# A change to a kernel

A Trainium2 kernel in raw Bass. Each change is traced through the code before it is run; then its result is given, and at the end why.

## The inputs

The reference program's inputs, by name, type and shape:

~~~text
x: float32 [12500, 256]
src: int32 [200000]
dst: int32 [200000]
L0_gnn_eps: float32 [1]
L0_gnn_W1: float32 [256, 512]
L0_gnn_b1: float32 [512]
L0_gnn_W2: float32 [512, 256]
L0_gnn_b2: float32 [256]
L0_gnn_gamma: float32 [256]
L0_gnn_beta: float32 [256]
L0_ffn_gate_w: float32 [256, 8]
L0_ffn_gate_b: float32 [8]
L0_ffn_w1: float32 [8, 256, 1024]
L0_ffn_b1: float32 [8, 1024]
L0_ffn_w2: float32 [8, 1024, 256]
L0_ffn_b2: float32 [8, 256]
~~~

## The kernel

This version passes the check below. Parts that the changes do not touch are left out, as marked.

~~~python
from contextlib import ExitStack
import numpy as np
import concourse.bass as bass
from concourse import mybir
ALU = mybir.AluOpType
ACT = mybir.ActivationFunctionType
AX = mybir.AxisListType
RMAX = bass.bass_isa.ReduceOp.max
F32 = mybir.dt.float32
F16 = mybir.dt.float16
I32 = mybir.dt.int32
U32 = mybir.dt.uint32
U8 = mybir.dt.uint8
P = 128
N = 12500
D = 256
NE = 200000
NX = 8
F = 1024
CAP = -(-5 * N // (4 * NX))
DK = D // P
# ... lines 22 to 24 left out
QT = 4
QN = QT * P
NQ = -(-N // QN)
NB = NQ * QT
ET = -(-NE // P)
EFULL = NE // P
ETAIL = NE - EFULL * P
GT = 8
RG = 4
NG = -(-ET // (GT * RG)) * RG
EP = NG * GT
PAD_DST = NB * P - QN + 255
SLOTS = QN * -(-CAP // QN)
SG = SLOTS // QN
ROW = D + 12
R5 = 5
X_SCALE, W_SCALE, MID_SCALE = 2.0 ** 10, 2.0 ** 8, 2.0 ** 4
# ... lines 42 to 44 left out
assert NQ % R5 == 0 and NG % RG == 0 and D == 2 * P and PAD_DST >= N
def walk(engine, stages, count, ring):
# ... lines 47 to 52 left out
    with engine.Fori(1, count // ring - 1) as it:
        for j in range(ring):
            for stage, lag in stages:
                stage(it * ring + j - lag, (j - lag) % ring, it if j >= lag else it - 1)
    for s in range(count - ring, count + max(lag for _, lag in stages)):
        step(s)
def wait_count(engine, sem, value, register, step=1):
    if isinstance(value, int):
        engine.wait_ge(sem, value)
    else:
        engine.wait_ge(sem, register)
        engine.reg_add(register, register, step)
def counter(engine, name, start):
    register = engine.alloc_register(name)
    engine.reg_mov(register, start)
    return register
def at(q, n=1):
    return bass.ds(q * n, n)
def kernel_program(nc, x, src, dst, src_tail, dst_tail, eps, W1, b1, W2, b2, gamma, beta, gate_w, gate_b,
                   w1, xb1, w2, xb2, out):
    table = nc.dram_tensor("table", (NB * P, 2 * D), F16, kind="Internal").ap()
    buf = nc.dram_tensor("slot_rows", (NX * SLOTS, ROW), F32, kind="Internal").ap()
    with ExitStack() as whole:
        def keep(name, shape, dt):
            return whole.enter_context(nc.sbuf_tensor(name, shape, dt))
# ... lines 78 to 80 left out
        with ExitStack() as gnn:
            def hold(name, shape, dt):
                return gnn.enter_context(nc.sbuf_tensor(name, shape, dt))
            nodes = hold("nodes", [P, NQ, QT * D], F32)
            src_all = hold("src_all", [P, EP], I32)
            dst_all = hold("dst_all", [P, EP], F32)
            ctl = hold("ctl", [P, NG], I32)
            base = hold("base", [P, NB], F32)
            iota = hold("iota", [P, P], F16)
            stats = hold("stats", [P, DK, NQ * 6], F32)
            W1s = hold("W1s", [P, DK, H1], F32)
            W2s = hold("W2s", [P, H1C, D], F32)
            b1s = hold("b1s", [P, H1C], F32)
            b2s = hold("b2s", [P, DK], F32)
            gam = hold("gam", [P, DK], F32)
            bet = hold("bet", [P, DK], F32)
            stage_norm(nc, x, src, dst, src_tail, dst_tail, eps, W1, b1, W2, b2, gamma, beta, table,
                       ident, onesf, epsc, nodes, src_all, dst_all, ctl, base, iota, W1s, W2s, b1s, b2s, gam, bet)
            stage_edges(nc, table, buf, ident, nodes, src_all, dst_all, ctl, base, iota, stats, W1s, W2s, b1s, b2s)
            stage_route(nc, x, gate_w, gate_b, buf, out, ident, onesf, epsc, nodes, stats, gam, bet)
        stage_experts(nc, buf, w1, xb1, w2, xb2, out, ident)
def stage_norm(nc, x, src, dst, src_tail, dst_tail, eps, W1, b1, W2, b2, gamma, beta, table,
               ident, onesf, epsc, nodes, src_all, dst_all, ctl, base, iota, W1s, W2s, b1s, b2s, gam, bet):
    with ExitStack() as ctx:
        def sb(name, shape, dt):
            return ctx.enter_context(nc.sbuf_tensor(name, shape, dt))
        def sem(name):
            return ctx.enter_context(nc.semaphore(name))
        xin = sb("n_xin", [P, R5, QT, D], F32)
        pair = sb("n_pair", [P, R5, QT, 2 * D], F16)
# ... lines 111 to 119 left out
        ext = sb("n_ext", [P, 2, NG], F32)
        low_of = sb("n_low_of", [P, NG], F32)
        allx = sb("n_allx", [P, 2, NG], F32)
        blki = sb("n_blki", [P, 2, NG], I32)
        blks = sb("n_blks", [P, 2, NG], I32)
        sfx = sb("n_sfx", [P, 2, NG + 128], F32)
        sfi = sb("n_sfi", [P, NG], I32)
        sfs = sb("n_sfs", [P, NG], I32)
        packed = sb("n_packed", [P, 2, NG], F32)
        s_x = [sem(f"n_x{j}") for j in range(R5)]
        s_tab = [sem(f"n_tab{j}") for j in range(R5)]
        s_pad, s_src, s_dst, s_w, s_eps = sem("n_pad"), sem("n_src"), sem("n_dst"), sem("n_w"), sem("n_eps_in")
        s_self, s_epsc, s_const, s_id = sem("n_self"), sem("n_epsc"), sem("n_const"), sem("n_id")
        s_stat, s_var, s_std, s_rst, s_xn = sem("n_stat"), sem("n_var"), sem("n_std"), sem("n_rst"), sem("n_xn")
        s_hi, s_term, s_lo = sem("n_hi"), sem("n_term"), sem("n_lo")
        s_ext, s_all, s_rng = sem("n_ext_s"), sem("n_all"), sem("n_rng")
        with nc.Block() as block:
            @block.sync
            def _(sp):
                def load(q, j, rnd):
# ... lines 140 to 142 left out
                    if isinstance(q, int) and q == NQ - 1:
                        sp.dma_start(xin[:, j, 0, :], x[q * QN:q * QN + P, :]).then_inc(s_x[j], 16)
                        sp.dma_start(xin[0:N - q * QN - P, j, 1, :], x[q * QN + P:N, :]).then_inc(s_x[j], 16)
                    else:
                        sp.dma_start(xin[:, j, :, :],
                                     x[at(q, QN), :].rearrange("(t p) d -> p t d", p=P)).then_inc(s_x[j], 16)
                def store(q, j, rnd):
                    sp.wait_ge(s_lo, q + 1)
                    sp.dma_start(table[at(q, QN), :].rearrange("(t p) d -> p t d", p=P),
# ... lines 152 to 160 left out
                sp.dma_start(src_all[:, 0:EFULL], src).then_inc(s_src, 16)
                sp.dma_start(src_all[0:ETAIL, EFULL:EFULL + 1], src_tail).then_inc(s_src, 16)
                with sp.Fori(1, NQ // R5 - 1) as it:
                    for j in range(R5):
                        store(it * R5 + j - R5, j, it - 1)
                        load(it * R5 + j, j, it)
# ... lines 167 to 175 left out
            def _(pool):
                nc.gpsimd.memset(src_all[:, EFULL:EP], 0).then_inc(s_pad, 1)
                nc.gpsimd.memset(dsti[:, EFULL:EP], PAD_DST).then_inc(s_pad, 1)
                nc.gpsimd.memset(epsl[:, :], EPS / X_SCALE**2).then_inc(s_epsc, 1)
# ... lines 180 to 189 left out
                def term(q, j, rnd):
                    wait_count(pool, s_xn, q + 1, normed)
                    nc.gpsimd.tensor_tensor(nodes[:, at(q), :].rearrange("p a b -> p (a b)"),
# ... lines 193 to 200 left out
                normed = counter(pool, "n_normed", R5 + 1)
# ... lines 202 to 206 left out
            def _(act):
                act.dma_start(W1s[:, :, :], W1.rearrange("(k p) f -> p k f", p=P)).then_inc(s_w, 16)
                act.dma_start(W2s[:, :, :], W2.rearrange("(k p) f -> p k f", p=P)).then_inc(s_w, 16)
# ... lines 210 to 212 left out
                def std(q, j, rnd):
                    act.wait_ge(s_var, q + 1)
                    nc.scalar.activation(sd[:, j, :], mv[:, j, :, 1], ACT.Sqrt, scale=1.0 / X_SCALE**2,
# ... lines 216 to 230 left out
            def _(dve):
                dve.wait_ge(s_eps, 16)
                nc.vector.tensor_scalar(selfs[:, :], epsb[:, :], 1.0, 1.0 / X_SCALE, ALU.add,
                                        ALU.mult).then_inc(s_self, 1)
                stat_seen = counter(dve, "n_stat_seen", R5 + 1)
# ... lines 236 to 252 left out
                                                   in1=rsl[:, j, :], op0=ALU.mult, op1=ALU.mult).then_inc(s_rst, 1)
                def low(q, j, rnd):
                    dve.wait_ge(s_hi, q + 1)
                    nc.vector.tensor_tensor(pair[:, j, :, D:2 * D], xin[:, j, :, :], pair[:, j, :, 0:D],
                                            ALU.subtract).then_inc(s_lo, 1)
                def ranges(q, j, rnd):
                    if not isinstance(q, int):
                        return
                    if q == 3:
                        dve.wait_ge(s_dst, 32)
                        nc.vector.tensor_copy(dst_all[:, :], dsti[:, :]).then_inc(s_rng, 1)
                        dve.wait_ge(s_rng, 1)
                        by_group = dst_all[:, :].rearrange("p (g t) -> p g t", t=GT)
                        nc.vector.tensor_reduce(low_of[:, :], by_group, AX.X, ALU.min).then_inc(s_ext, 1)
                        nc.vector.tensor_reduce(ext[:, 1, :], by_group, AX.X, ALU.max).then_inc(s_ext, 1)
                        dve.wait_ge(s_ext, 2)
                        nc.vector.tensor_scalar(ext[:, 0, :], low_of[:, :], -1.0, None, ALU.mult).then_inc(s_ext, 1)
                    if q == NQ - R5:
                        link = [1]
                        def then(ins):
                            link[0] += 1
                            ins.then_inc(s_rng, 1)
                            dve.wait_ge(s_rng, link[0])
                        dve.wait_ge(s_all, 1)
                        nc.vector.tensor_scalar(blki[:, 0, :], allx[:, 0, :], -1.0, None, ALU.mult).then_inc(s_rng, 1)
                        nc.vector.tensor_copy(blki[:, 1, :], allx[:, 1, :]).then_inc(s_rng, 1)
                        link[0] += 2
                        dve.wait_ge(s_rng, link[0])
                        then(nc.vector.tensor_scalar(blks[:, :, :], blki[:, :, :], 7, None, ALU.arith_shift_right))
                        then(nc.vector.memset(sfx[:, :, :], float(NB)))
                        then(nc.vector.tensor_copy(sfx[:, 0, 0:NG - 1], blks[:, 0, 1:NG]))
                        for k in range(8):
                            then(nc.vector.tensor_tensor(sfx[:, (k + 1) % 2, 0:NG], sfx[:, k % 2, 0:NG],
                                                         sfx[:, k % 2, 1 << k:(1 << k) + NG], ALU.min))
                        then(nc.vector.tensor_copy(sfi[:, :], sfx[:, 0, 0:NG]))
                        then(nc.vector.tensor_scalar(sfs[:, :], sfi[:, :], 2, None, ALU.arith_shift_right))
                        then(nc.vector.tensor_scalar(packed[:, 0, :], blks[:, 1, :], 128.0, 128.0, ALU.mult, ALU.add))
                        then(nc.vector.scalar_tensor_tensor(out=packed[:, 1, :], in0=sfs[:, :], scalar=16384.0,
                                                            in1=packed[:, 0, :], op0=ALU.mult, op1=ALU.add))
                        nc.vector.tensor_tensor(ctl[:, :], packed[:, 1, :], blks[:, 0, :], ALU.add)
                walk(dve, [(stat, 0), (norm, 1), (low, 2), (ranges, 0)], NQ, R5)
def stage_edges(nc, table, buf, ident, nodes, src_all, dst_all, ctl, base, iota, stats, W1s, W2s, b1s, b2s):
    with ExitStack() as ctx:
        def sb(name, shape, dt):
            return ctx.enter_context(nc.sbuf_tensor(name, shape, dt))
        def psum(name, shape, dt):
# ... lines 299 to 318 stand in the diff
            sem("e_hrow_s"), sem("e_turn"), sem("e_hT_s"), sem("e_up_s"), sem("e_mid_s"), sem("e_down_s"),
            sem("e_h2"))
        blocks_of = nodes[:, :, :].rearrange("p q (t d) -> p (q t) d", d=D)
# ... lines 322 to 347 stand in the diff
                                bass.IndirectOffsetOnAxis(ap=idx[:, r, t:t + 1], axis=0)).then_inc(s_got[r], 16)
            @block.tensor
            def _(pe):
                turn = pe.alloc_register("turn")
                done = pe.alloc_register("done")
                pe.reg_mov(turn, 1)
                made = pe.alloc_register("made")
                pe.reg_mov(done, 0)
                pe.reg_mov(made, 0)
                pe.sem_inc(s_free, RG)
                pe.sem_inc(s_turn, 1)
                def transposes(q):
                    pe.wait_ge(s_hrow, q + 1)
                    for k in range(DK):
                        for t in range(QT):
                            ins = nc.tensor.transpose(turned[:, k, t * P:(t + 1) * P],
                                                      hrow[:, t, k * P:(k + 1) * P], ident[:, :])
                    ins.then_inc(s_turn, 1)
                def products(q):
                    pe.wait_ge(s_hT, q + 1)
                    for c in range(H1C):
                        if c >= 2:
                            pe.wait_ge(s_mid, q * H1C + c - 1)
                        for k in range(DK):
                            ins = nc.tensor.matmul(up[:, c % 2, :], W1s[:, k, c * P:(c + 1) * P], hT[:, k, :],
                                                   start=(k == 0), stop=(k == DK - 1))
                        ins.then_inc(s_up, 1)
                    pe.wait_ge(s_mid, q * H1C + H1C)
                    for c in range(DK):
                        for k in range(H1C):
                            ins = nc.tensor.matmul(down[:, c, :], W2s[:, k, c * P:(c + 1) * P], mid[:, k, :],
                                                   start=(k == 0), stop=(k == H1C - 1))
                    ins.then_inc(s_down, 1)
                def quad(number):
                    return nc.s_assert_within(number, 0, NQ - 1,
                                              skip_runtime_bounds_check_because="stage_norm packs it")
                with pe.Fori(0, NG // RG) as it:
                    for r in range(RG):
                        word = pe.value_load(ctl[0:1, at(it * RG + r)], min_val=0, max_val=1 << 20)
                        first = pe.snap(word % 128)
                        end = pe.snap((word // 128) % 128)
# ... lines 389 to 406 stand in the diff
                                with pe.If(number > 0):
                                    products(quad(pe.snap(made)))
                                    pe.reg_add(made, made, 1)
                                transposes(quad(number))
                        pe.reg_mov(done, whole)
                products(NQ - 1)
            @block.scalar
            def _(act):
                def mlp(q):
                    act.wait_ge(s_turn, q + 2)
                    nc.scalar.activation(hT[:, :, :], turned[:, :, :], ACT.Identity).then_inc(s_hT, 1)
                    for c in range(H1C):
                        act.wait_ge(s_up, q * H1C + c + 1)
                        nc.scalar.activation(mid[:, c, :], up[:, c % 2, :], ACT.Relu,
                                             bias=b1s[:, c:c + 1]).then_inc(s_mid, 1)
                    act.wait_ge(s_down, q + 1)
                    for c in range(DK):
                        nc.scalar.activation(
                            nodes[:, at(q), c * QN:(c + 1) * QN].rearrange("p a b -> p (a b)"), down[:, c, :],
                            ACT.Identity, bias=b2s[:, c:c + 1]).then_inc(s_h2, 1)
                with act.Fori(0, NQ) as q:
                    mlp(q)
            @block.vector
            def _(dve):
# ... lines 431 to 449 stand in the diff
                    for c in range(DK):
                        nc.vector.bn_stats(stats[:, c, at(q, 6)], nodes[:, at(q), c * QN:c * QN + width].rearrange(
                            "p a b -> p (a b)"))
                def quad(number):
                    return nc.s_assert_within(number, 0, NQ - 1,
                                              skip_runtime_bounds_check_because="stage_norm packs it")
                def block_no(register):
                    return at(nc.s_assert_within(dve.snap(register), 0, NB - 1,
                                                 skip_runtime_bounds_check_because="stage_norm packs it"))
                with dve.Fori(0, NG // RG) as it:
                    for r in range(RG):
                        word = dve.value_load(ctl[0:1, at(it * RG + r)], min_val=0, max_val=1 << 20)
                        first = dve.snap(word % 128)
# ... lines 463 to 489 stand in the diff
                                nc.vector.tensor_scalar(hrow[:, :, :].rearrange("p t d -> p (t d)"),
                                                        nodes[:, at(q), :].rearrange("p a b -> p (a b)"),
                                                        1.0, None, ALU.mult).then_inc(s_hrow, 1)
                                with dve.If(number > 1):
                                    batch_stats(quad(dve.snap(measured)))
                                    dve.reg_add(measured, measured, 1)
                            dve.wait_ge(s_flush, flushed)
                            dve.reg_add(flushed, flushed, 1)
                        dve.reg_mov(done, whole)
                batch_stats(NQ - 2)
                batch_stats(NQ - 1, N - (NQ - 1) * QN)
def stage_route(nc, x, gate_w, gate_b, buf, out, ident, onesf, epsc, nodes, stats, gam, bet):
    with ExitStack() as ctx:
        def sb(name, shape, dt):
            return ctx.enter_context(nc.sbuf_tensor(name, shape, dt))
        def psum(name, shape, dt):
            return ctx.enter_context(nc.psum_tensor(name, shape, dt))
        def sem(name):
            return ctx.enter_context(nc.semaphore(name))
        bnv = sb("r_bnv", [P, DK, 2], F32)
        bns = sb("r_bns", [P, DK], F32)
        bnr = sb("r_bnr", [P, DK], F32)
        scale = sb("r_scale", [P, DK], F32)
        ms = sb("r_ms", [P, DK], F32)
        shift = sb("r_shift", [P, DK], F32)
        gw = sb("r_gw", [P, DK, NX], F32)
        gb = sb("r_gb", [P, NX], F32)
        tri = sb("r_tri", [P, P], F32)
        rev = sb("r_rev", [P, NX], F32)
        node1 = sb("r_node1", [P, NB], F32)
        xin = sb("r_xin", [P, R5, QT, D], F32)
        row = sb("r_row", [P, R5, QT, ROW], F32)
        hbn = sb("r_hbn", [P, DK, QN], F32)
        xn = sb("r_xn", [P, QT, D], F32)
        xT = sb("r_xT", [P, DK, QN], F32)
        st = sb("r_st", [P, R5, QT, 6], F32)
        mv = sb("r_mv", [P, R5, QT, 2], F32)
        sd = sb("r_sd", [P, R5, QT], F32)
        lg = sb("r_lg", [P, QT, NX], F32)
        mx = sb("r_mx", [P, QT], F32)
        cand = sb("r_cand", [P, QT, NX], F32)
        best = sb("r_best", [P, QT], F32)
        hot = sb("r_hot", [P, QT, NX], F32)
        seen = sb("r_seen", [P, QT + 1, NX], F32)
        mine = sb("r_mine", [P, QT, NX], F32)
        pos = sb("r_pos", [P, QT], F32)
# ... lines 536 to 540 left out
        turned = psum("r_turned", [P, QT, D], F32)
        back = psum("r_back", [P, DK, QN], F32)
        logit = psum("r_logit", [P, QT, NX], F32)
        count = psum("r_count", [P, QT, NX], F32)
        s_gw, s_const, s_tri, s_rows, s_bn = sem("r_gw_s"), sem("r_const"), sem("r_tri_s"), sem("r_rows"), sem("r_bn")
        s_bnsd = sem("r_bnsd")
        s_x = [sem(f"r_x{j}") for j in range(R5)]
        s_out = [sem(f"r_out{j}") for j in range(R5)]
        s_scat = [sem(f"r_scat{j}") for j in range(R5)]
        s_hbn, s_turn, s_x2, s_var, s_std, s_rstd, s_xn, s_back, s_xT, s_logit = (
            sem("r_hbn_s"), sem("r_turn"), sem("r_x2_s"), sem("r_var"), sem("r_std"), sem("r_rstd"), sem("r_xn_s"),
            sem("r_back_s"), sem("r_xT_s"), sem("r_logit_s"))
        s_stat, s_hotv, s_hot, s_count, s_slotv, s_slot, s_node = (
            sem("r_stat"), sem("r_hotv"), sem("r_hot_s"), sem("r_count_s"), sem("r_slotv"), sem("r_slot_s"),
            sem("r_node_s"))
        with nc.Block() as block:
            @block.sync
            def _(sp):
                sp.dma_start(gw[:, :, :], gate_w.rearrange("(k p) e -> p k e", p=P)).then_inc(s_gw, 16)
                sp.dma_start(gb[:, :], gate_b.unsqueeze(0).broadcast_to((P, NX))).then_inc(s_gw, 16)
                def load(q, j, rnd):
                    if not (isinstance(rnd, int) and rnd == 0):
                        sp.wait_ge(s_x2, q - R5 + 1)
                    if isinstance(q, int) and q == NQ - 1:
                        sp.dma_start(xin[:, j, 0, :], x[q * QN:q * QN + P, :]).then_inc(s_x[j], 16)
                        sp.dma_start(xin[0:N - q * QN - P, j, 1, :], x[q * QN + P:N, :]).then_inc(s_x[j], 16)
                    else:
                        sp.dma_start(xin[:, j, :, :],
                                     x[at(q, QN), :].rearrange("(t p) d -> p t d", p=P)).then_inc(s_x[j], 16)
                def store(q, j, rnd):
                    sp.wait_ge(s_x2, q + 1)
                    if isinstance(q, int) and q == NQ - 1:
                        sp.dma_start(out[q * QN:q * QN + P, :], row[:, j, 0, 0:D]).then_inc(s_out[j], 16)
                        sp.dma_start(out[q * QN + P:N, :], row[0:N - q * QN - P, j, 1, 0:D]).then_inc(s_out[j], 16)
                    else:
                        sp.dma_start(out[at(q, QN), :].rearrange("(t p) d -> p t d", p=P),
                                     row[:, j, :, 0:D]).then_inc(s_out[j], 16)
# ... lines 578 to 581 left out
            def _(pool):
                ready = counter(pool, "r_ready", R5 + 1)
                nc.gpsimd.memset(row[:, :, :, D + 3:D + 4], 0.0).then_inc(s_rows, 1)
                nc.gpsimd.memset(seen[:, :, :], 0.0).then_inc(s_const, 1)
                nc.gpsimd.iota(rev[:, :], pattern=[[-1, NX]], base=NX, channel_multiplier=0,
# ... lines 587 to 591 left out
                bound = pool.to_reg(NX * SLOTS - 1)
                def scatter(q, j, rnd):
                    wait_count(pool, s_slot, q + 1, ready)
                    for t in range(QT):
                        pool.indirect_dma_start(
                            buf, bass.IndirectOffsetOnAxis(ap=slots[:, j, t:t + 1], axis=0), row[:, j, t, :], None,
# ... lines 598 to 603 left out
            def _(pe):
                def turn(q, j, rnd):
# ... lines 606 to 608 left out
                    for t in range(QT):
                        for k in range(DK):
# ... lines 611 to 613 left out
                def turn_back(q, j, rnd):
# ... lines 615 to 617 left out
                    for k in range(DK):
                        for t in range(QT):
                            ins = nc.tensor.transpose(back[:, k, t * P:(t + 1) * P],
                                                      xn[:, t, k * P:(k + 1) * P], ident[:, :])
                    ins.then_inc(s_back, 1)
                def gate(q, j, rnd):
# ... lines 624 to 626 left out
                    for t in range(QT):
                        for k in range(DK):
                            ins = nc.tensor.matmul(logit[:, t, :], xT[:, k, t * P:(t + 1) * P], gw[:, k, :],
                                                   start=(k == 0), stop=(k == DK - 1))
                    ins.then_inc(s_logit, 1)
                def counts(q, j, rnd):
# ... lines 633 to 635 left out
                    nc.tensor.matmul(count[:, :, :], tri[:, :], hot[:, :, :], start=True, stop=False)
# ... lines 637 to 640 left out
                walk(pe, [(counts, 4), (turn, 1), (gate, 3), (turn_back, 2)], NQ, R5)
            @block.scalar
            def _(act):
# ... lines 644 to 646 left out
                def norm(q, j, rnd):
                    if not (isinstance(q, int) and q == 0):
                        act.wait_ge(s_turn, q)
                    for k in range(DK):
                        ins = nc.scalar.activation(
                            hbn[:, k, :], nodes[:, at(q), k * QN:(k + 1) * QN].rearrange("p a b -> p (a b)"),
                            ACT.Identity, bias=shift[:, k:k + 1], scale=scale[:, k:k + 1])
                    ins.then_inc(s_hbn, 1)
                def rows(q, j, rnd):
# ... lines 656 to 658 left out
                    for t in range(QT):
                        ins = nc.scalar.activation(xn[:, t, :], row[:, j, t, 0:D], ACT.Identity,
                                                   bias=row[:, j, t, D + 1:D + 2], scale=row[:, j, t, D:D + 1])
# ... lines 662 to 665 left out
                def columns(q, j, rnd):
# ... lines 667 to 669 left out
                    nc.scalar.activation(xT[:, :, :], back[:, :, :], ACT.Identity).then_inc(s_xT, 1)
                walk(act, [(columns, 3), (rows, 2), (norm, 0), (std, 1)], NQ, R5)
            @block.vector
            def _(dve):
                for k in range(DK):
# ... lines 675 to 687 left out
                stat_seen = counter(dve, "r_stat_seen", R5)
                def add(q, j, rnd):
# ... lines 690 to 697 left out
                    nc.vector.tensor_tensor(row[:, j, :, 0:D], turned[:, :, :], xin[:, j, :, :],
                                            ALU.add).then_inc(s_x2, 1)
                    dve.wait_ge(s_x2, q + 1)
                    for t in range(QT):
                        ins = nc.vector.bn_stats(st[:, j, t, :], row[:, j, t, 0:D])
# ... lines 703 to 707 left out
                def norm(q, j, rnd):
                    dve.wait_ge(s_std, q + 1)
                    nc.vector.reciprocal(row[:, j, :, D], sd[:, j, :]).then_inc(s_rstd, 1)
                    dve.wait_ge(s_rstd, q * 2 + 1)
                    nc.vector.scalar_tensor_tensor(out=row[:, j, :, D + 1], in0=mv[:, j, :, 0], scalar=-1.0,
                                                   in1=row[:, j, :, D], op0=ALU.mult, op1=ALU.mult
                                                   ).then_inc(s_rstd, 1)
                def pick(q, j, rnd):
                    CH = 10
                    def then(k, ins):
                        ins.then_inc(s_hotv, 1)
                        dve.wait_ge(s_hotv, q * CH + k)
# ... lines 720 to 722 left out
                    then(1, nc.vector.tensor_tensor(lg[:, :, :], logit[:, :, :],
                                                    gb[:, :].unsqueeze(1).broadcast_to((P, QT, NX)), ALU.add))
                    then(2, nc.vector.tensor_reduce(mx[:, :], lg[:, :, :], AX.X, ALU.max))
                    then(3, nc.vector.tensor_tensor(row[:, j, :, D + 4:ROW], lg[:, :, :],
                                                    mx[:, :].unsqueeze(2).broadcast_to((P, QT, NX)), ALU.subtract))
                    then(4, nc.vector.scalar_tensor_tensor(
                        out=cand[:, :, :], in0=row[:, j, :, D + 4:ROW], scalar=0.0,
                        in1=rev[:, :].unsqueeze(1).broadcast_to((P, QT, NX)), op0=ALU.is_ge, op1=ALU.mult))
                    then(5, nc.vector.tensor_reduce(best[:, :], cand[:, :, :], AX.X, ALU.max))
                    nc.vector.tensor_tensor(hot[:, :, :], rev[:, :].unsqueeze(1).broadcast_to((P, QT, NX)),
                                            best[:, :].unsqueeze(2).broadcast_to((P, QT, NX)),
                                            ALU.is_equal).then_inc(s_hotv, 1)
                    then(7, nc.vector.tensor_copy(seen[:, 0, :], seen[:, QT, :]))
                    for t in range(QT - 1):
                        then(8 + t, nc.vector.tensor_tensor(seen[:, t + 1, :], seen[:, t, :], hot[:, t, :], ALU.add))
                    nc.vector.tensor_tensor(seen[:, QT, :], seen[:, QT - 1, :], hot[:, QT - 1, :],
                                            ALU.add).then_inc(s_hot, 1)
                def place(q, j, rnd):
                    CH = 7
                    def then(k, ins):
                        ins.then_inc(s_slotv, 1)
                        dve.wait_ge(s_slotv, q * CH + k)
                    dve.wait_ge(s_count, q + 1)
                    dve.wait_ge(s_hot, q + 1)
                    then(1, nc.vector.tensor_tensor(mine[:, :, :], count[:, :, :], hot[:, :, :], ALU.mult))
                    then(2, nc.vector.tensor_reduce(pos[:, :], mine[:, :, :], AX.X, ALU.add))
                    then(3, nc.vector.scalar_tensor_tensor(out=slot[:, :], in0=best[:, :], scalar=-float(SLOTS),
# ... lines 750 to 752 left out
                    then(5, nc.vector.tensor_scalar(pad[:, :], node1[:, at(q, QT)], float(N), SKIP, ALU.is_gt,
                                                    ALU.mult))
                    nc.vector.tensor_scalar(row[:, j, :, D + 2], node1[:, at(q, QT)], 1.0, None,
                                            ALU.mult).then_inc(s_slotv, 1)
                    then(7, nc.vector.scalar_tensor_tensor(out=slot2[:, :], in0=slot[:, :],
                                                           scalar=float(NX * SLOTS - 1), in1=over[:, :],
                                                           op0=ALU.add, op1=ALU.add))
                    nc.vector.tensor_tensor(slots[:, j, :], slot2[:, :], pad[:, :], ALU.add).then_inc(s_slot, 1)
                walk(dve, [(place, 4), (add, 1), (pick, 3), (norm, 1)], NQ, R5)
def stage_experts(nc, buf, w1, xb1, w2, xb2, out, ident):
    with ExitStack() as ctx:
        def sb(name, shape, dt):
            return ctx.enter_context(nc.sbuf_tensor(name, shape, dt))
        def psum(name, shape, dt):
            return ctx.enter_context(nc.psum_tensor(name, shape, dt))
        def sem(name):
            return ctx.enter_context(nc.semaphore(name))
        NS = NX * SG
        R8 = 2 * SG
        RR = 4
        MB = 4
        w1f = sb("x_w1f", [P, DK, F], F32)
        w2f = sb("x_w2f", [P, FC, D], F32)
        b1f = sb("x_b1f", [P, FC], F32)
        w1h = sb("x_w1h", [P, 2, DK, F], F16)
        w1l = sb("x_w1l", [P, 2, DK, F], F16)
        w2h = sb("x_w2h", [P, 2, FC, D], F16)
        w2l = sb("x_w2l", [P, 2, FC, D], F16)
        b1s = sb("x_b1s", [P, 2, FC], F32)
        b2s = sb("x_b2s", [P, 2, D], F32)
        row = sb("x_row", [P, RR, QT, ROW], F32)
        xn = sb("x_xn", [P, QT, D], F32)
        xTh = sb("x_xTh", [P, 2, DK, QN], F16)
        xTl = sb("x_xTl", [P, 2, DK, QN], F16)
        midf = sb("x_midf", [P, MB, QN], F32)
        midh = sb("x_midh", [P, 2, FC, QN], F16)
        midl = sb("x_midl", [P, 2, FC, QN], F16)
        ex = sb("x_ex", [P, QT, NX], F32)
# ... lines 791 to 800 left out
        first_row = sb("x_first_row", [1, NX, SG], F32)
        taken = sb("x_taken", [1, NX, SG], F32)
        groups = sb("x_groups", [1, NX // 2, 2], F32)
        words = sb("x_words", [1, NX // 2], I32)
        turned = psum("x_turned", [P, DK, QN], F32)
        up = psum("x_up", [P, MB, QN], F32)
        down = psum("x_down", [P, QT, D], F32)
        s_row = [sem(f"x_row{j}") for j in range(RR)]
        s_scat = [sem(f"x_scat{j}") for j in range(RR)]
        s_zero, s_first, s_groups, s_w, s_whi, s_split = (
            sem("x_zero"), sem("x_first"), sem("x_groups_s"), sem("x_w"), sem("x_whi"), sem("x_split"))
        s_xn, s_turn, s_xT, s_xlo, s_up, s_mid, s_mlo, s_down, s_exp, s_meta, s_yv, s_res = (
            sem("x_xn_s"), sem("x_turn"), sem("x_xT_s"), sem("x_xlo"), sem("x_up_s"), sem("x_mid_s"), sem("x_mlo"),
            sem("x_down_s"), sem("x_exp"), sem("x_meta"), sem("x_yv"), sem("x_res_s"))
# ... lines 815 to 818 left out
        def group_counts(engine):
            word = engine.alloc_register("round_word")
            engine.wait_ge(s_groups, 3)
            def take(s, j, rnd):
                if j == 0:
                    engine.reg_mov(word, engine.value_load(words[0:1, at(rnd)], min_val=0, max_val=63))
            def branch(own, j, work, skip):
                if j == 0:
                    engine.reg_mov(own, word)
                used = engine.snap(engine.snap(own) % 8) if j < SG else engine.snap(engine.snap(own) // 8)
# ... lines 829 to 833 left out
        with nc.Block() as block:
            @block.sync
            def _(sp):
                def weights(s, j, rnd):
                    e = expert(j, rnd)
                    if j % SG or (isinstance(s, int) and e + 1 >= NX):
# ... lines 840 to 845 left out
                def fetch(e, h):
                    sp.dma_start(w1f[:, :, :], w1[at(e), :, :].rearrange("a (k p) f -> p (a k) f", p=P)).then_inc(s_w, 16)
                    sp.dma_start(w2f[:, :, :], w2[at(e), :, :].rearrange("a (k p) d -> p (a k) d", p=P)).then_inc(s_w, 16)
                    with nc.allow_non_contiguous_dma(reason="small vector"):
                        sp.dma_start(b1f[:, :], xb1[at(e), :].rearrange("a (c p) -> p (a c)", p=P)).then_inc(s_w, 16)
                    sp.dma_start(b2s[:, h, :], xb2[at(e), :].broadcast_to((P, D))).then_inc(s_w, 16)
                def load(s, j, rnd):
                    if not (isinstance(s, int) and s < RR):
                        sp.wait_ge(s_res, s - RR + 1)
                    sp.dma_start(row[:, j % RR, :, :],
                                 buf[at(s, QN), :].rearrange("(t p) d -> p t d", p=P)).then_inc(s_row[j % RR], 16)
                with nc.allow_non_contiguous_dma(reason="one word of the first slot of each group"):
                    sp.dma_start(first_row[:, :, :], buf.rearrange("(e g n) d -> n e g d", g=SG, n=QN)[0:1, :, :, D + 2]
# ... lines 859 to 862 left out
            def _(pool):
                take, branch = group_counts(pool)
                lows = pool.alloc_register("lows_word")
                ready = counter(pool, "x_ready", R8 + 1 - 3)
# ... lines 867 to 887 left out
                nc.gpsimd.memset(res[:, :, :, :], 0.0).then_inc(s_zero, 1)
# ... lines 889 to 892 left out
            def _(pe):
                take, branch = group_counts(pe)
                ups = pe.alloc_register("ups_word")
                downs = pe.alloc_register("downs_word")
                def turn(s, j, rnd):
# ... lines 898 to 900 left out
                    for k in range(DK):
# ... lines 902 to 905 left out
                def product_up(s, j, rnd):
                    h = j // SG
                    def work():
                        pe.wait_ge(s_split, expert(j, rnd) + 1)
                        pe.wait_ge(s_xlo, s + 1)
                        for c in range(FC):
# ... lines 912 to 914 left out
                            passes = [(w, x, k) for k in range(DK) for w, x in ((w1h, xTh), (w1h, xTl), (w1l, xTh))]
                            for n, (w, x, k) in enumerate(passes):
                                ins = nc.tensor.matmul(up[:, c % MB, :], w[:, h, k, cols], x[:, j % 2, k, :],
# ... lines 918 to 924 left out
                def product_down(s, j, rnd):
                    h = j // SG
                    def work():
# ... lines 928 to 930 left out
                        for t in range(QT):
# ... lines 932 to 934 left out
                            for n, (m, w, k) in enumerate(passes):
                                ins = nc.tensor.matmul(down[:, t, :], m[:, j % 2, k, rows], w[:, h, k, :],
# ... lines 937 to 943 left out
                walk(pe, [(take, 0), (turn, 0), (product_up, 1), (product_down, 2)], NS, R8)
            @block.scalar
            def _(act):
                take, branch = group_counts(act)
                mids = act.alloc_register("mids_word")
                def columns(s, j, rnd):
# ... lines 950 to 952 left out
                    nc.scalar.activation(xTh[:, j % 2, :, :], turned[:, :, :], ACT.Identity,
                                         scale=X_SCALE).then_inc(s_xT, 1)
                def expo(s, j, rnd):
# ... lines 956 to 958 left out
                    nc.scalar.activation(ex[:, :, :], row[:, j % RR, :, D + 4:ROW], ACT.Exp).then_inc(s_exp, 1)
                def hidden(s, j, rnd):
                    h = j // SG
                    def work():
# ... lines 963 to 965 left out
                        for c in range(FC):
# ... lines 967 to 969 left out
                            for m in (midf[:, c % MB, :], midh[:, j % 2, c, :]):
                                ins = nc.scalar.activation(m, up[:, c % MB, :], ACT.Relu, bias=b1s[:, h, c:c + 1],
                                                           scale=MID_SCALE / (X_SCALE * W_SCALE))
# ... lines 973 to 993 left out
            def _(dve):
# ... lines 995 to 1042 left out
                def finish(s, j, rnd):
                    r = j % RR
                    def then(k, ins):
                        ins.then_inc(s_yv, 1)
                        dve.wait_ge(s_yv, s * 7 + k)
# ... lines 1048 to 1073 left out
                dve.wait_ge(s_zero, 1)
# ... lines 1075 to 1091 left out
    ins, aps = {}, {}
# ... lines 1093 to 1099 left out
~~~

## The check

Each version is built for the chip and then run in the instruction-level simulator with its race detector on. The run must end, and the outputs must be finite and agree with the reference within bounds. A version can fail by a data race, a semaphore race, a deadlock, NaN or inf, wrong values, a read of memory that it has not written, or a refusal by the build. The simulator fills memory that was never written with NaN and refuses most reads of bytes that still belong to an earlier tile.

## Change 1, to the kernel above

~~~diff
--- before.py
+++ after.py
@@ -299,20 +299,23 @@
             return ctx.enter_context(nc.psum_tensor(name, shape, dt))
         def sem(name):
             return ctx.enter_context(nc.semaphore(name))
+        HR = 4
+        LAG = 2
         ZR = 8
         got = sb("e_got", [P, RG, GT, 2 * D], F16)
         idx = sb("e_idx", [P, RG, GT], I32)
-        hot = sb("e_hot", [P, 2, GT, P], F16)
+        hot = sb("e_hot", [P, HR, GT, P], F16)
         hrow = sb("e_hrow", [P, QT, D], F32)
         hT = sb("e_hT", [P, DK, QN], F32)
         mid = sb("e_mid", [P, H1C, QN], F32)
         zero = sb("e_zero", [P, ZR * ROW], F32)
-        sums = psum("e_sums", [P, 2, 2 * D], F32)
+        sums = psum("e_sums", [P, HR, D], F32)
         turned = psum("e_turned", [P, DK, QN], F32)
         up = psum("e_up", [P, 2, QN], F32)
         down = psum("e_down", [P, DK, QN], F32)
         s_flush = sem("e_flush")
-        s_free, s_idx, s_zero, s_zeroed = sem("e_free"), sem("e_idx_s"), sem("e_zero_s"), sem("e_zeroed")
+        s_free, s_zero, s_zeroed = sem("e_free"), sem("e_zero_s"), sem("e_zeroed")
+        s_idx = [sem(f"e_idx{h}") for h in range(2)]
         s_got = [sem(f"e_got{r}") for r in range(RG)]
         s_hot, s_sum, s_add = sem("e_hot_s"), sem("e_sum"), sem("e_add")
         s_hrow, s_turn, s_hT, s_up, s_mid, s_down, s_h2 = (
@@ -322,26 +325,37 @@
         with nc.Block() as block:
             @block.sync
             def _(sp):
+                ZERO = NX * SLOTS // (P * ZR)
+                def indices(n, h):
+                    sp.dma_start(idx[:, 2 * h:2 * h + 2, :],
+                                 src_all[:, at(n * 2 + h, 2 * GT)]).then_inc(s_idx[h], 16)
+                def next_indices(it):
+                    for h in range(2):
+                        for r in range(2 * h, 2 * h + 2):
+                            sp.wait_ge(s_got[r], it * (16 * GT) + 16 * GT)
+                        indices(it + 1, h)
+                for h in range(2):
+                    indices(0, h)
                 sp.wait_ge(s_zero, 1)
-                with sp.Fori(0, NX * SLOTS // (P * ZR)) as c:
-                    sp.wait_ge(s_got[0], c * (16 * GT) + 16 * GT)
-                    sp.dma_start(buf[at(c, P * ZR), :].rearrange("(p r) d -> p (r d)", p=P),
+                with sp.Fori(0, ZERO) as it:
+                    next_indices(it)
+                    sp.dma_start(buf[at(it, P * ZR), :].rearrange("(p r) d -> p (r d)", p=P),
                                  zero[:, :]).then_inc(s_zeroed, 16)
-                sp.wait_ge(s_zeroed, 16 * (NX * SLOTS // (P * ZR)))
+                with sp.Fori(ZERO, NG // RG - 1) as it:
+                    next_indices(it)
+                sp.wait_ge(s_zeroed, 16 * ZERO)
             @block.gpsimd
             def _(pool):
-                free = pool.alloc_register("free")
-                have = pool.alloc_register("have")
-                pool.reg_mov(free, 1)
-                pool.reg_mov(have, 1)
+                free = counter(pool, "free", 1)
+                have = [counter(pool, f"have{h}", 16) for h in range(2)]
                 nc.gpsimd.memset(zero[:, :], 0.0).then_inc(s_zero, 1)
-                with pool.Fori(0, NG // RG) as it:
+                with pool.Fori(0, NG // RG):
                     for r in range(RG):
+                        if r % 2 == 0:
+                            pool.wait_ge(s_idx[r // 2], have[r // 2])
+                            pool.reg_add(have[r // 2], have[r // 2], 16)
                         pool.wait_ge(s_free, free)
                         pool.reg_add(free, free, 1)
-                        nc.gpsimd.tensor_copy(idx[:, r, :], src_all[:, at(it * RG + r, GT)]).then_inc(s_idx, 1)
-                        pool.wait_ge(s_idx, have)
-                        pool.reg_add(have, have, 1)
                         for t in range(GT):
                             pool.indirect_dma_start(
                                 got[:, r, t, :], None, table,
@@ -389,18 +403,18 @@
                         whole = pe.snap(word // 16384)
                         pe.wait_ge(s_got[r], it * (16 * GT) + 16 * GT)
                         with pe.Fori(first, end):
-                            half = pe.snap(turn) % 2
+                            place = pe.snap(turn) % HR
                             pe.wait_ge(s_hot, turn)
                             pe.wait_ge(s_add, turn)
                             pe.reg_add(turn, turn, 1)
                             for t in range(GT):
                                 for part in range(2):
-                                    ins = nc.tensor.matmul(sums[:, half, 0:D], hot[:, half, t, :],
+                                    ins = nc.tensor.matmul(sums[:, place, :], hot[:, place, t, :],
                                                            got[:, r, t, part * D:(part + 1) * D],
                                                            start=(t == 0 and part == 0),
                                                            stop=(t == GT - 1 and part == 1))
                             ins.then_inc(s_sum, 1)
-                        pe.wait_ge(s_sum, turn)
+                        pe.wait_ge(s_sum, pe.snap(pe.snap(turn) + 1))
                         pe.sem_inc(s_free, 1)
                         with pe.If(pe.snap(done) < whole):
                             with pe.Fori(done, whole) as number:
@@ -431,19 +445,24 @@
                 turn = dve.alloc_register("turn")
                 done = dve.alloc_register("done")
                 last = dve.alloc_register("last")
+                older = dve.alloc_register("older")
                 flushed = dve.alloc_register("flushed")
                 dve.reg_mov(turn, 1)
                 dve.reg_mov(done, 0)
                 measured = dve.alloc_register("measured")
                 dve.reg_mov(last, 0)
+                dve.reg_mov(older, 0)
                 dve.reg_mov(measured, 0)
                 dve.reg_mov(flushed, 1)
-                nc.vector.memset(sums[:, :, 0:D], 0.0).then_inc(s_sum, 1)
-                dve.wait_ge(s_sum, 1)
+                nc.vector.memset(sums[:, :, :], 0.0).then_inc(s_sum, LAG)
+                dve.wait_ge(s_sum, LAG)
                 dve.sem_inc(s_add, 1)
-                def add_sums(half, b):
+                def place_of(back):
+                    return dve.snap(dve.snap(turn) + (HR - back)) % HR
+                def add_sums(back, b):
+                    place = dve.snap(place_of(back))
                     row = blocks_of[:, b, :].rearrange("p a d -> p (a d)")
-                    return nc.vector.scalar_tensor_tensor(out=row, in0=sums[:, half, 0:D], scalar=1.0 / X_SCALE,
+                    return nc.vector.scalar_tensor_tensor(out=row, in0=sums[:, place, :], scalar=1.0 / X_SCALE,
                                                           in1=row, op0=ALU.mult, op1=ALU.add)
                 def batch_stats(q, width=QN):
                     dve.wait_ge(s_h2, q * DK + DK)
@@ -463,27 +482,30 @@
                         end = dve.snap((word // 128) % 128)
                         whole = dve.snap(word // 16384)
                         with dve.Fori(first, end) as number:
-                            half, other = dve.snap(dve.snap(turn) % 2), dve.snap((dve.snap(turn) + 1) % 2)
-                            b, before = block_no(number), block_no(last)
+                            place = dve.snap(place_of(0))
+                            b, before = block_no(number), block_no(older)
                             nc.vector.scalar_tensor_tensor(
-                                out=hot[:, half, :, :],
+                                out=hot[:, place, :, :],
                                 in0=dst_all[:, at(it * RG + r, GT)].unsqueeze(2).broadcast_to((P, GT, P)),
                                 scalar=base[:, b], in1=iota[:, :].unsqueeze(1).broadcast_to((P, GT, P)),
                                 op0=ALU.subtract, op1=ALU.is_equal).then_inc(s_hot, 1)
                             dve.wait_ge(s_sum, turn)
                             dve.wait_ge(s_add, turn)
-                            add_sums(other, before).then_inc(s_add, 1)
+                            add_sums(LAG, before).then_inc(s_add, 1)
+                            dve.reg_mov(older, last)
                             dve.reg_mov(last, number)
                             dve.reg_add(turn, turn, 1)
                         with dve.If(dve.snap(done) < whole):
-                            half = dve.snap((dve.snap(turn) + 1) % 2)
-                            before = block_no(last)
-                            dve.wait_ge(s_sum, turn)
+                            before, newest = block_no(older), block_no(last)
+                            dve.wait_ge(s_sum, dve.snap(dve.snap(turn) + 1))
                             dve.wait_ge(s_add, turn)
-                            add_sums(half, before).then_inc(s_flush, 1)
-                            dve.wait_ge(s_flush, flushed)
-                            dve.reg_add(flushed, flushed, 1)
-                            nc.vector.memset(sums[:, :, 0:D], 0.0).then_inc(s_flush, 1)
+                            def then(ins):
+                                ins.then_inc(s_flush, 1)
+                                dve.wait_ge(s_flush, flushed)
+                                dve.reg_add(flushed, flushed, 1)
+                            then(add_sums(2, before))
+                            then(add_sums(1, newest))
+                            nc.vector.memset(sums[:, :, :], 0.0).then_inc(s_flush, 1)
                             with dve.Fori(done, whole) as number:
                                 q = quad(number)
                                 dve.wait_ge(s_turn, q + 1)
~~~

### Trace

1. Hunks in order.
- Hunk 1: `HR = 4`, `LAG = 2`; `hot` goes from 2 to 4 places; `sums` goes from `[P, 2, 2 * D]` to `[P, HR, D]`; `s_idx` becomes two semaphores.
- Hunk 2: SP fills `idx` by DMA from `src_all` in two halves, with the zero stores of `buf` interleaved. Pool drops its `tensor_copy` and waits on `s_idx[r // 2]`.
- Hunk 3: PE uses `place = turn % HR` and waits on `s_sum` at `turn + 1`.
- Hunk 4: DVE gains `older`. Its memset raises `s_sum` by 2, and `add_sums` takes a distance back.
- Hunk 5: the DVE loop adds the sum of two turns ago, and the flush adds two places and then clears.

2. Constants. NQ = 25 and NB = 100. ET = 1563, so NG = 196, EP = 1568 and NG // RG = 49. CAP = 1954, SLOTS = 2048, and ZERO = 16384 / 1024 = 16.

3. Index trips. `indices(0, h)` loads trip 0. The first loop, it = 0..15, loads trips 1..16. The second, `Fori(ZERO, NG // RG - 1)`, runs it = 16..47 and loads 17..48. The last slice is `at(97, 16)`, columns 1552..1567, inside EP. All 49 trips are covered.

4. Can `idx` be overwritten while a gather reads it? SP waits for `s_got[r]` at `it * 128 + 128` for both r of the half. Each r receives 8 gathers of 16 per trip, so that is the full count. Pool cannot issue the next trip of this half before SP's new load, so no later gather can fill the count. `have[h]` starts at 16 and steps by 16. One load is in flight per semaphore, and the next follows gathers that followed Pool's wait. Order and counts hold.

5. Operands of the new DMA: the destination is `[128, 2, 8]` and the source `[128, 16]`, 16 int32 each per partition in the same order. The Trainium skill does not say whether the builder demands equal ranks, so a small doubt stays. Source and destination are both SBUF, which a DMA may reach. The writes of `src_all` belong to the earlier block, whose final waits are in left-out lines.

6. Can SP and Pool lock? SP needs half 0 gathered before reloading half 0, and Pool reaches half 1 with indices already loaded. `s_zero` is raised by Pool's first instruction. The chain advances.

7. Counts on DVE and PE. The memset gives `s_sum` = 2, and `sem_inc` gives `s_add` = 1. At turn 1 PE waits for `s_hot` ≥ 1 and `s_add` ≥ 1, writes place 1, and `s_sum` becomes 3. DVE at turn 1 reads place (1 + 4 − 2) % 4 = 3, which is zero, and adds it to block 0. At turn 3 DVE waits for `s_sum` ≥ 3, so turn 1 is finished, and reads place 1 for `older`, the block of turn 1. In general `s_sum` ≥ n means turn n − 2 is complete. The values are right.

8. Is `hot[n % 4]` rewritten too early? Before turn n, DVE passed `s_sum` ≥ n − 1, so PE turn n − 3 is complete, and the old reader was n − 4. It is safe.

9. Flush after turn n: the register is n + 1, and `s_sum` ≥ n + 2 means turn n is complete. `add_sums(2)` takes place n − 1 with `older`, and `add_sums(1)` takes place n with `last`. `s_add` is n + 1, as waited. `s_flush` and `flushed` advance three each. PE's next write needs the next `s_hot`, issued after the wait that covers the memset. The sequence closes.

10. After a flush, two turns add zero to `older` and `last`. Could ACT be writing those blocks? ACT writes `nodes` of quad q only after `products(q)`, which PE runs at the next quad's flush. A quad spans about 8 groups (196 / 25), and each group has at least one turn, so two turns normally pass first. For ordinary data this is no fault.

11. PSUM geometry. Previously each half spanned `2 * D` fp32 = 2048 bytes, one bank, with only `0:D` used. Now a place is 256 × 4 = 1024 bytes. Places 0 and 1 share one 2 KiB bank, and places 2 and 3 share the next. The printed tiles `turned`, `up` and `down` take 4096 bytes each, so all 8 banks are filled with two for `sums`.

12. Does `start` on place 1 harm place 0? The Trainium skill's PSUM page says it clears bits over the whole bank, not data. PE finishes one turn's 16 matmuls before the next, so no open group is damaged and values survive.

13. Which turns of PE can coincide with DVE's add of turn k, reading place k − 2? PE turn k is allowed by `s_add` ≥ k and writes place k % 4, always in the other bank. PE turn k − 1 is also possible: DVE waits `s_sum` ≥ k, which proves only turn k − 2 complete. `s_add` ≥ k is DVE's own count. The write of turn k − 1 is therefore unordered with the add of turn k.

14. With k = 2: DVE reads place 0 after `s_sum` ≥ 2, already met by the memset, while PE turn 1 writes place 1. Both are in bank 0, all 128 partitions. With k = 4: DVE reads place 2 after turn 2, while PE turn 3 writes place 3, both in bank 1. With k = 3, place 1 against place 2, the banks differ. So every even k is exposed.

15. Is the overlap real in time? With its group's gathers landed, PE turn k − 1 starts when `hot` of k − 1 is written. DVE then does one 256-element add, a 1024-element `hot` and the next add, about 1.7 µs in. Sixteen matmuls of N = 256 take about 1.7 µs warm by issue gap and 3.4 µs cold. Turn 2 meets the cold array, so an overlap is likely. The Trainium skill's PSUM page states that a TensorE write and a VectorE read in one bank and quadrant collide even on disjoint columns, and that nothing in hardware arbitrates.

16. Space: `hot` grows by 4096 bytes per partition. The listed large tiles stay well below the limit.

17. Weighing: counts, buffer reuse and flush arithmetic hold. The unordered PE write and DVE read in one bank arise from the second turn on. Remaining doubts are the DMA's rank difference and whether the detector works by bank or by byte. The forecast is a PSUM bank conflict on `sums`.

Verdict before the run: it fails with a data race (chance of passing: 35 in 100).

### Result

The version failed with a data race.

~~~text
PsumBankConflict: PSUM bank conflict (core 0): PE WRITE(e_sums) and the earlier DVE READ(e_sums) both use PSUM bank 0, partitions 0-31, and nothing orders them: the earlier instruction is DVE instruction #303 and engine PE is only synchronized with DVE instructions through #300.
Prior Instruction I-2136 : DVE TensorScalarPtr out=[dt.float32@nodes_set:R[DVE_tmp_2134][[25600, 128], [1, 256]]] in=[dt.float32@e_sums_set:R[DVE_tmp_2145][[1024, 128], [1, 256]], 0.0009765625, dt.float32@nodes_set:R[DVE_tmp_2134][[25600, 128], [1, 256]]] op0=AluOpType.mult reverse0=False op1=AluOpType.add reverse1=False apply_transpose=False is_tensor_scalar_addr=False is_scalar_tensor_tensor=True is_tensor_tensor_scan=False negate_second_output=False  update:S[e_add]++1
Current Instruction I-1135 :  PE Matmult out=[dt.float32@e_sums_set:R[PE_tmp_1133][[1024, 128], [1, 256]]] in=[dt.float16@e_got_set:[[16384, 128], [1, 256]], dt.float16@e_hot_set:R[PE_tmp_1127][[4096, 128], [1, 128]]] start_tensor_calc=True stop_tensor_calc=False tile_size=(128, 128) tile_position=(0, 0) 
~~~

## Trying a fix

Step 14 found it. DVE instruction #303, the `e_sums` read of bank 0, fits turn 2's add; the PE Matmult I-1135 fits turn 1's write, which is synchronized only through #300. The repair must alternate banks by turn and hold each write until that turn's add.

~~~diff
--- before.py
+++ after.py
@@ -310,5 +310,5 @@
         mid = sb("e_mid", [P, H1C, QN], F32)
         zero = sb("e_zero", [P, ZR * ROW], F32)
-        sums = psum("e_sums", [P, HR, D], F32)
+        sums = psum("e_sums", [P, 2, 2 * D], F32)
         turned = psum("e_turned", [P, DK, QN], F32)
         up = psum("e_up", [P, 2, QN], F32)
@@ -406,9 +406,9 @@
                             place = pe.snap(turn) % HR
                             pe.wait_ge(s_hot, turn)
+                            pe.reg_add(turn, turn, 1)
                             pe.wait_ge(s_add, turn)
-                            pe.reg_add(turn, turn, 1)
                             for t in range(GT):
                                 for part in range(2):
-                                    ins = nc.tensor.matmul(sums[:, place, :], hot[:, place, t, :],
+                                    ins = nc.tensor.matmul(sums[:, place % 2, 0:D], hot[:, place, t, :],
                                                            got[:, r, t, part * D:(part + 1) * D],
                                                            start=(t == 0 and part == 0),
@@ -463,5 +463,5 @@
                     place = dve.snap(place_of(back))
                     row = blocks_of[:, b, :].rearrange("p a d -> p (a d)")
-                    return nc.vector.scalar_tensor_tensor(out=row, in0=sums[:, place, :], scalar=1.0 / X_SCALE,
+                    return nc.vector.scalar_tensor_tensor(out=row, in0=sums[:, place % 2, 0:D], scalar=1.0 / X_SCALE,
                                                           in1=row, op0=ALU.mult, op1=ALU.add)
                 def batch_stats(q, width=QN):
~~~

Turn k writes bank k % 2 only after add k has emptied it; add k needs turn k - 2, so turn k - 1 may still overlap it in the other bank. No cycle arises: add k never needs turn k. The lag, four `hot` places and flush remain, and PSUM stays at 8 banks. The nested remainder and a later hidden fault are the remaining risks, both small. Chance of passing: 87 in 100.

The patched version failed with a data race.

~~~text
RaceCondition: Single-core race (core 0)
WRITE(nodes) without proper synchronization with prior op READ(nodes) which is DVE instruction #391, but this WRITE is only synchronized with DVE instructions through #390.
Prior Instruction I-2647 : DVE TensorScalarPtr out=[dt.float32@e_hrow_set:[[1024, 128], [1, 1024]]] in=[dt.float32@nodes_set:R[DVE_tmp_2652][[25600, 128], [1, 1024]], 1] op0=AluOpType.mult reverse0=False op1=AluOpType.bypass reverse1=False apply_transpose=False is_tensor_scalar_addr=False is_scalar_tensor_tensor=False is_tensor_tensor_scan=False negate_second_output=False  update:S[e_hrow_s]++1
[cut]
~~~

### A second try, on top of the first

The `PsumBankConflict` is gone, and a second fault that it hid shows. The prior read, DVE #391, is the flush's `tensor_scalar` from `nodes` into `hrow`. The later write is cut off; being synchronized through #390, it fits the zero add of the next turn. Turn n + 1 writes through `older`, the block of turn n - 1, which can lie in the quad just copied; `block_no(older)` set this off, since `block_no(last)` tends to lie one quad further. The DVE waits for `s_flush` after that copy but never for `s_hrow`. A repair can order the copy before any later add. Each copied quad raises `s_hrow` once, so its count is `whole` after the loop. Waiting there covers `older` and `last` in both following turns.

~~~diff
--- before.py
+++ after.py
@@ -518,4 +518,5 @@
                             dve.wait_ge(s_flush, flushed)
                             dve.reg_add(flushed, flushed, 1)
+                            dve.wait_ge(s_hrow, whole)
                         dve.reg_mov(done, whole)
                 batch_stats(NQ - 2)
~~~

The wait completes the read into `hrow` before either zero add. Quads 0 to whole - 1 give exactly `whole` increments, all from DVE instructions already issued, so it cannot lock. PE waits for `s_add` through the latest turn before `products`, which keeps those adds before ACT's writes when two turns separate flushes. The cut message and a third hidden fault leave some doubt. Chance of passing: 85 in 100.

The patched version passed the check.

The run confirms both orders together under the check; it was not run on a chip. The first patch was run alone and met the second fault; the second was not run without the first. The first try's "must" is too strong: DVE could instead wait for turn k - 1 before add k, at the cost of the lag. The patch cures both faults but gives up `sums`' four places and PE turn k's overlap with add k, and makes DVE wait for the `hrow` copy. The zero adds remain: against ACT's writes of `nodes` they still rest on two turns between flushes, so `older` and `last` deserve mending too.

## Why change 1 failed

The first rule comes from the Trainium skill's PSUM page: accesses by two engines are kept apart by bank and quadrant, not bytes. Before the change each half had its own 2 KiB bank, so disjoint halves were also disjoint banks.

The second rule is that DVE's program order alone does not pass the check: a DVE write needs a wait or an explicit drain that orders it after DVE's own earlier read of the same bytes. The kernel before had no such wait either. Its first add after a flush went through `last` alone, the newest block, so likely past the quad just copied.

On a chip, overlap of the PE write and the DVE read raises PSUM_COLLISION and mostly returns wrong data to the reader, so that harm is real; not run there. The second fault's harm on a chip is not shown: the later write adds zero.

The trace in hindsight. Steps 11, 13 and 14 decided the first fault: the 1024-byte places, the wait that proves only turn k − 2, and places 0 and 1 in bank 0.

Step 14, "So every even k is exposed", is too broad. When a flush falls between turns k − 1 and k, `dve.wait_ge(s_sum, dve.snap(dve.snap(turn) + 1))` has already proved turn k − 1 complete.

The result settles step 17's doubt about bank or byte, and step 5's rank doubt: the kernel built, and the patched version keeps that DMA.

Step 10 found the zero adds to `older` and `last` but weighed them against ACT alone. Its "For ordinary data this is no fault" holds against ACT but is false of the zero adds as a whole: such an add also meets DVE's own read of `nodes` into `hrow`, which the second run refused. The writing instruction is cut from that message; that it is the add follows from the printed counts and code, and the one DVE wait that let the check pass agrees. So step 17's "flush arithmetic hold" covers values, not order.

To carry over. When a change packs a PSUM ring so that two places share a 2 KiB bank, check each reader's wait against the writer of the neighbouring place as well as the writer of its own. Count what the semaphore proves after its initial increment. When a lag grows, check the late writes, even those that add zero, against every reader and writer of their target, those on the same engine included.
